# A change to a kernel

A Trainium2 kernel in raw Bass. Each change is traced through the code before it is run; then its result is given, and at the end why.

## The inputs

From the reference program:

~~~python
kernel_name = 'mk_adj_resnorm_d2_adj_256_c15996'
_drawn_inputs = setup_inputs
def setup_inputs(seed: int = 0):
    np.random.seed(seed)
    _w = jnp.asarray
    def _rec_inputs():
        import jax
        import jax.numpy as jnp
        _gk = jax.random.key(seed)
        x = 7.22e-05 + 1 * jax.random.normal(jax.random.fold_in(_gk, 1), (16, 1024, 256), jnp.float32)
        _a = jax.random.bernoulli(jax.random.fold_in(_gk, 2), 0.00390625, (16, 1024, 1024))
        _a = jnp.logical_or(_a, jnp.swapaxes(_a, -1, -2))
        _a = jnp.logical_or(_a, jnp.eye(1024, dtype=bool))
        adj = _a.astype(jnp.int32)
        return x, adj
    x, adj = _rec_inputs()
    def _L0_gnn_setup():
        import jax, jax.numpy as jnp
        import numpy as np
        B, S, D = (64, 512, 256)
        def _leaky(x):
            return jnp.where(x >= 0, x, 0.2 * x)
        key = jax.random.key(seed)
        k = jax.random.split(key, 6)
        stdv = 1.0 / np.sqrt(D)
        return {'hidden': jax.random.normal(k[0], (B, S, D), dtype=jnp.float32), 'adj': jax.random.randint(k[1], (B, S, S), 0, 5, dtype=jnp.int32), 'a0': jax.random.uniform(k[2], (D, 1), jnp.float32, -stdv, stdv), 'a1': jax.random.uniform(k[3], (D, 1), jnp.float32, -stdv, stdv), 'a2': jax.random.uniform(k[4], (D, 1), jnp.float32, -stdv, stdv), 'a3': jax.random.uniform(k[5], (D, 1), jnp.float32, -stdv, stdv), 'bias': jnp.zeros((D,), dtype=jnp.float32)}
    _L0_gnn_all = _L0_gnn_setup()
    _L0_gnn_in = {k: v for k, v in _L0_gnn_all.items() if k in ('a0', 'a1', 'a2', 'a3', 'bias', )}
    del _L0_gnn_all
    def _L1_gnn_setup():
        import jax, jax.numpy as jnp
        import numpy as np
        ALPHA = 0.2
        key = jax.random.key(seed)
        k1, k2, k3, k4 = jax.random.split(key, 4)
        B, N, F_IN, F_OUT = (4, 4096, 256, 256)
        h = jax.random.normal(k1, (B, N, F_IN), dtype=jnp.float32)
        adj = jax.random.randint(k2, (B, N, N), 0, 2, dtype=jnp.int32)
        std_W = 1.414 * np.sqrt(2.0 / (F_IN + F_OUT))
        W = jax.random.normal(k3, (F_IN, F_OUT), dtype=jnp.float32) * std_W
        std_a = 1.414 * np.sqrt(2.0 / (1 + 2 * F_OUT))
        a = jax.random.normal(k4, (1, 2 * F_OUT), dtype=jnp.float32) * std_a
        return {'h': h, 'adj': adj, 'W': W, 'a': a}
    _L1_gnn_all = _L1_gnn_setup()
    _L1_gnn_in = {k: v for k, v in _L1_gnn_all.items() if k in ('W', 'a', )}
    del _L1_gnn_all
    return {
        "x": x,
        "adj": adj,
        "L0_gnn_a0": _L0_gnn_in["a0"],
        "L0_gnn_a1": _L0_gnn_in["a1"],
        "L0_gnn_a2": _L0_gnn_in["a2"],
        "L0_gnn_a3": _L0_gnn_in["a3"],
        "L0_gnn_bias": _L0_gnn_in["bias"],
        "L1_gnn_W": _L1_gnn_in["W"],
        "L1_gnn_a": _L1_gnn_in["a"],
    }
def setup_inputs(seed=0):
    import zlib
    import numpy as np
    out = dict(_drawn_inputs(seed))
    spreads = {'L0_gnn_bias': (0.0, 0.1)}
    factors = {}
    for name, (base, spread) in spreads.items():
        noise = np.random.default_rng([zlib.crc32(name.encode()), seed]).standard_normal(out[name].shape)
        drawn = base * np.exp(spread * noise) if base else spread * noise
        out[name] = jnp.asarray(drawn.astype(out[name].dtype))
    for name, factor in factors.items():
        out[name] = (out[name] * factor).astype(out[name].dtype)
    return out
~~~

## The kernel

This version passes the check below. Parts that the changes do not touch are left out, as marked.

~~~python
import numpy as np
import concourse.bass as bass
from concourse import mybir
from contextlib import ExitStack
P = 128
FP32 = mybir.dt.float32
FP32R = mybir.dt.float32r
BF16 = mybir.dt.bfloat16
INT32 = mybir.dt.int32
ALU = mybir.AluOpType
ACT = mybir.ActivationFunctionType
AX = mybir.AxisListType
SLOPE = 0.2
EPS = 1e-5
RANGE_MAX = 40.0
LEAST_ROWSUM = 1e-30
class Signals:
    def __init__(self, sem, tag, general):
        self.x_loaded = sem(tag + "x_loaded")
        self.adj_loaded = [sem(tag + f"adj_loaded{i}") for i in range(4)]
        self.out_stored = [sem(tag + f"out_stored{i}") for i in range(1 if general else 8)]
        self.xT = sem(tag + "xT")
        self.xT_hi = sem(tag + "xT_hi")
        self.xT_lo = sem(tag + "xT_lo")
        self.h_hi = sem(tag + "h_hi")
        self.h_lo = sem(tag + "h_lo")
        self.xb = sem(tag + "xb")
        self.logits = sem(tag + "logits")
        self.scaled = sem(tag + "scaled")
        self.leaky = sem(tag + "leaky")
        self.tanh = sem(tag + "tanh")
        if general:
            self.codes = sem(tag + "codes")
        if general:
            self.codes_kept = sem(tag + "codes_kept")
        else:
            self.codes_turned = [sem(tag + f"codes_turned{i}") for i in range(4)]
        self.mask0 = sem(tag + "mask0")
        self.hi0 = sem(tag + "hi0")
        self.lo0 = sem(tag + "lo0")
        self.agg0 = sem(tag + "agg0")
        self.resid0 = sem(tag + "resid0")
        self.stats0 = sem(tag + "stats0")
        self.moments0 = sem(tag + "moments0")
        self.var0 = sem(tag + "var0")
        self.rstd0 = sem(tag + "rstd0")
        self.x1 = sem(tag + "x1")
        self.x1T = sem(tag + "x1T")
        self.x1T_kept = sem(tag + "x1T_kept")
        self.proj = sem(tag + "proj")
        self.sd = sem(tag + "sd")
        self.scale = sem(tag + "scale")
        self.H = sem(tag + "H")
        self.ones = sem(tag + "ones")
        self.squares = sem(tag + "squares")
        self.range_seen = sem(tag + "range_seen")
        self.E = sem(tag + "E")
        self.spread = sem(tag + "spread")
        self.G = sem(tag + "G")
        self.mask1 = sem(tag + "mask1")
        self.agg1 = sem(tag + "agg1")
        self.rowsum = sem(tag + "rowsum")
        self.rinv = sem(tag + "rinv")
        self.elu_exp = sem(tag + "elu_exp")
        self.relu = sem(tag + "relu")
        self.elu = sem(tag + "elu")
        self.resid1 = sem(tag + "resid1")
        self.stats1 = sem(tag + "stats1")
        self.moments1 = sem(tag + "moments1")
        self.var1 = sem(tag + "var1")
        self.rstd1 = sem(tag + "rstd1")
        self.shift1 = sem(tag + "shift1")
        self.y = sem(tag + "y")
        if general:
            self.plus1 = sem(tag + "plus1")
            self.gx = sem(tag + "gx")
            self.g_hi = sem(tag + "g_hi")
            self.g_lo = sem(tag + "g_lo")
# ... lines 79 to 82 left out
            self.exp1 = sem(tag + "exp1")
        else:
            self.codes_watched = sem(tag + "codes_watched")
            self.watch_kept = sem(tag + "watch_kept")
            self.mirror = sem(tag + "mirror")
            self.mirror_used = sem(tag + "mirror_used")
def two_graph_layers(nc, x, adj, a0, a1, a2, a3, bias, W, a, out):
    B, N, D = x.shape
    NT = N // P
    KD = D // P
    HC = D + 2
    KINDS = 4
    XT_STEP = {2: 0, 3: 1, 4: 2, 5: 3}
    EDGE = NT // 2
    SLOT1 = [4, 5, 0, 1, 2, 3, 4, 5]
    ROWS = [7, 6, 5, 0, 1, 2, 3, 4]
    CHUNKS = []
    for J in ROWS:
        n = NT - J
        cut = J + (n + 1) // 2 if n > 4 else NT
        CHUNKS.append((J, J, cut))
        if cut < NT:
            CHUNKS.append((J, cut, NT))
    NCH = len(CHUNKS)
    ROW_END = {J: max(k for k in range(NCH) if CHUNKS[k][0] == J) + 1 for J in ROWS}
    MIRRORS = []
    for t in range(NT):
        for j in range(t + 1, NT, 4):
            MIRRORS.append((t, j, min(j + 4, NT)))
    NM = len(MIRRORS)
    x_v = x.rearrange("b (t p) d -> b p t d", p=P)
    adj_v = adj.rearrange("b (t p) j -> b t p j", p=P)
    out_v = out.rearrange("b (t p) d -> b t p d", p=P)
    ctx = ExitStack()
    with ctx:
        def sb(name, shape, dt=FP32):
            return ctx.enter_context(nc.sbuf_tensor(name, shape, dt))
        def bank(name):
            return ctx.enter_context(nc.psum_tensor(name, [P, 512], FP32))
        def sem(name):
            return ctx.enter_context(nc.semaphore(name))
        ident = sb("ident", [P, P])
        ident_bf = sb("ident_bf", [P, P], BF16)
        ones_col = sb("ones_col", [P, 1])
        neg_half = sb("neg_half", [P, 1])
        eps_col = sb("eps_col", [P, 1])
        a_col = sb("a_col", [P, KINDS, KD])
        bias_bc = sb("bias_bc", [P, D])
        W_ext = sb("W_ext", [P, KD, HC])
        x_raw = sb("x_raw", [P, NT, D])
        xb = sb("xb", [P, NT, D])
        h_hi = sb("h_hi", [P, NT, D], FP32R)
        h_lo = sb("h_lo", [P, NT, D], FP32R)
        hT_hi = sb("hT_hi", [P, KD, N], FP32R)
        hT_lo = sb("hT_lo", [P, KD, N], FP32R)
        gT_hi = sb("gT_hi", [P, KD, N], FP32R)
        gT_lo = sb("gT_lo", [P, KD, N], FP32R)
        score = sb("score", [P, NT // 2, N + N // 2])
        code_nat = sb("code_nat", [P, 4, N], BF16)
        codeT = sb("codeT", [P, NT, N], BF16)
        watch_junk = sb("watch_junk", [P, N], BF16)
        watch_sum = sb("watch_sum", [P, NT])
        watch_max = sb("watch_max", [P, NT])
        coef = sb("coef", [P, 6, N])
        coef_hi = sb("coef_hi", [P, 4, NT, P], FP32R)
        coef_lo = sb("coef_lo", [P, 4, NT, P], FP32R)
        resid = sb("resid", [P, 2, D])
        stats = sb("stats", [P, 2, 6])
        moments = sb("moments", [P, 2, 2])
        var_eps = sb("var_eps", [P, 2, 1])
        rstd = sb("rstd", [P, 2, 1])
        neg_mean = sb("neg_mean", [P, 2, 1])
        shift = sb("shift", [P, 2, 1])
        zero_col = sb("zero_col", [P, 1])
        x1 = sb("x1", [P, NT, D])
        x1T = sb("x1T", [P, 2, KD, P])
        H = sb("H", [P, NT, HC])
        sd = sb("sd", [P, NT, 2])
        sd_sq = sb("sd_sq", [P, NT, 2])
        watch_range = sb("watch_range", [P, NT, 2])
        scale_col = sb("scale_col", [P, NT])
        E_col = sb("E_col", [P, NT])
        g_col = sb("g_col", [P, NT])
        rowsum = sb("rowsum", [P, 2, 1])
        rinv = sb("rinv", [P, 2, 1])
        eluE = sb("eluE", [P, 2, D])
        reluP = sb("reluP", [P, 2, D])
        flag_parts = sb("flag_parts", [P, 3])
        flag_f = sb("flag_f", [P, 1])
        flag_i = sb("flag_i", [1, 1], INT32)
        lg_bank = [bank(f"lg_bank{i}") for i in range(2)]
        acc_bank = [bank(f"acc_bank{i}") for i in range(2)]
        tr_bank = [bank(f"tr_bank{i}") for i in range(2)]
        xt_bank = bank("xt_bank")
        hh_bank = bank("hh_bank")
        a_bc = score[:, 3, 0:2 * D]
        gx = score[:, 1, 0:KD * P].rearrange("p (c i) -> p c i", c=KD)
        G_row = score[:, 2, 0:N]
        spread_bank = hh_bank[:, 512 - P:512]
        F = Signals(sem, "f_", False)
        GEN = Signals(sem, "g_", True)
        weights_loaded = sem("weights_loaded")
        ident_made = sem("ident_made")
        consts_made = sem("consts_made")
        setup_step = sem("setup_step")
        weights_ready = sem("weights_ready")
        dve_past = sem("dve_past")
        sp_past = sem("sp_past")
        flag_step = sem("flag_step")
        flag_summed = sem("flag_summed")
        flag_ready = sem("flag_ready")
        N_WEIGHT_DMAS = KINDS + 3
        LAST = B - 1
        def f32(ap):
            return ap.bitcast(FP32)
        def score_at(J, c0, c1):
            if J < NT // 2:
                return score[:, J, c0 * P:c1 * P]
            return score[:, J - NT // 2, (c0 + NT // 2) * P:(c1 + NT // 2) * P]
        def blocks(ap):
            return ap.rearrange("p (j i) -> p j i", i=P)
        block = ctx.enter_context(nc.Block())
        @block.sync
        def _(sp):
            for k, ak in enumerate((a0, a1, a2, a3)):
                with nc.allow_non_contiguous_dma(reason="one column of 256 values"):
                    sp.dma_start(a_col[:, k, :], ak.rearrange("(c p) o -> p (c o)", p=P)).then_inc(weights_loaded, 16)
            sp.dma_start(W_ext[:, :, 0:D], W.rearrange("(c p) o -> p c o", p=P)).then_inc(weights_loaded, 16)
            sp.dma_start(bias_bc[:, :], bias.partition_broadcast(P)).then_inc(weights_loaded, 16)
            sp.dma_start(a_bc[:, :], a[0, :].partition_broadcast(P)).then_inc(weights_loaded, 16)
            def load_x(S, b):
                sp.dma_start(x_raw[:, :, :], x_v[b, :, :, :]).then_inc(S.x_loaded, 16)
            def store(S, b, t):
                sp.wait_ge(S.y, NT * b + t + 1)
                sp.sem_inc(sp_past, 1)
                sp.dma_start(out_v[b, t, :, :], x1[:, t, :]).then_inc(S.out_stored[t if S is F else 0], 16)
            def turn_codes(b, t, first):
                sp.wait_ge(F.adj_loaded[t % 4], 32 * b + 16 * (t // 4) + 16)
                sp.sem_inc(sp_past, 1)
                if not first:
                    for made in (F.mask1, F.codes_watched):
                        sp.wait_ge(made, NT * (b - 1) + t + 1)
                        sp.sem_inc(sp_past, 1)
                sp.dma_start_transpose(codeT[:, t, :].rearrange("p (j i) -> p j i", i=P),
                                       code_nat[:, t % 4, :]).then_inc(F.codes_turned[t % 4], 16)
            def graph(b, loads, nxt=True):
                if nxt:
                    for t in range(NT):
                        turn_codes(b + 1, t, False)
                for t in range(NT):
                    if loads and t == 2:
                        for made, count in ((F.xb, NT * b + 2 * NT), (F.xT, 4 * b + 8), (F.h_lo, 4 * b + 8)):
                            sp.wait_ge(made, count)
                            sp.sem_inc(sp_past, 1)
                        load_x(F, b + 2)
                    store(F, b, t)
            load_x(F, 0)
            sp.wait_ge(F.h_lo, 4)
            sp.wait_ge(F.xb, NT)
            sp.wait_ge(F.xT, 4)
            sp.sem_inc(sp_past, 1)
            load_x(F, 1)
            for t in range(NT):
                turn_codes(0, t, True)
            with sp.Fori(0, LAST - 1) as b:
                graph(b, True)
            graph(LAST - 1, False)
            graph(LAST, False, False)
            for s in F.out_stored:
                sp.wait_ge(s, 16 * B)
            sp.wait_ge(flag_ready, 1)
            flag = sp.value_load(flag_i[0:1, 0:1], min_val=0, max_val=512)
            with sp.If(flag > 0):
                with sp.Fori(0, B) as b:
                    load_x(GEN, b)
                    for t in range(NT):
                        store(GEN, b, t)
                    sp.wait_ge(GEN.out_stored[0], 16 * NT * (b + 1))
                    sp.sem_inc(sp_past, 1)
        @block.gpsimd
        def _(pool):
            nc.gpsimd.memset(ident[:, :], 0.0).then_inc(ident_made, 1)
            nc.gpsimd.memset(ident_bf[:, :], 0.0).then_inc(ident_made, 1)
            nc.gpsimd.memset(ones_col[:, :], 1.0).then_inc(consts_made, 1)
            nc.gpsimd.memset(neg_half[:, :], -0.5).then_inc(consts_made, 1)
            nc.gpsimd.memset(eps_col[:, :], EPS).then_inc(consts_made, 1)
            nc.gpsimd.memset(zero_col[:, :], 0.0).then_inc(consts_made, 1)
            pool.wait_ge(ident_made, 2)
            for m in (ident, ident_bf):
                nc.gpsimd.affine_select(out=m[:, :], in_=m[:, :], compare_op=ALU.not_equal, fill=1.0, base=0,
                                        pattern=[[-1, P]], channel_multiplier=1).then_inc(ident_made, 1)
            def load_adj(S, b, t, first):
                if not first:
                    if S is F:
                        pool.wait_ge(F.codes_turned[t % 4], 32 * b + 16 * (t // 4))
                    else:
                        pool.wait_ge(S.codes, NT * b + t - 3)
                pool.dma_start(code_nat[:, t % 4, :], adj_v[b, t, :, :]).then_inc(S.adj_loaded[t % 4], 16)
            def low_x(S, b, c):
                pool.wait_ge(S.h_hi, 4 * b + c + 1)
                nc.gpsimd.tensor_tensor(h_lo[:, 2 * c:2 * c + 2, :], x_raw[:, 2 * c:2 * c + 2, :],
                                        f32(h_hi[:, 2 * c:2 * c + 2, :]), ALU.subtract).then_inc(S.h_lo, 1)
            def add_bias(S, b, t):
                nc.gpsimd.tensor_tensor(xb[:, t, :], x_raw[:, t, :], bias_bc[:, :], ALU.add).then_inc(S.xb, 1)
            def low0(S, b, t):
                pool.wait_ge(S.hi0, NT * b + t + 1)
                nc.gpsimd.tensor_tensor(coef_lo[:, t % 4, :, :], blocks(coef[:, t % 4, :]),
                                        f32(coef_hi[:, t % 4, :, :]), ALU.subtract).then_inc(S.lo0, 1)
            def power0(S, b, t):
                pool.wait_ge(S.moments0, NT * b + t + 1)
                nc.gpsimd.tensor_tensor(var_eps[:, t % 2, :], moments[:, t % 2, 1:2], eps_col[:, :],
                                        ALU.add).then_inc(S.var0, 1)
                pool.wait_ge(S.var0, NT * b + t + 1)
                nc.gpsimd.tensor_tensor(rstd[:, t % 2, :], var_eps[:, t % 2, :], neg_half[:, :],
                                        ALU.pow).then_inc(S.rstd0, 1)
            def power1(S, b, t):
                pool.wait_ge(S.moments1, NT * b + t + 1)
                nc.gpsimd.tensor_tensor(neg_mean[:, t % 2, :], zero_col[:, :], moments[:, t % 2, 0:1], ALU.subtract)
                nc.gpsimd.tensor_tensor(var_eps[:, t % 2, :], moments[:, t % 2, 1:2], eps_col[:, :],
                                        ALU.add).then_inc(S.var1, 1)
                pool.wait_ge(S.var1, NT * b + t + 1)
                nc.gpsimd.tensor_tensor(rstd[:, t % 2, :], var_eps[:, t % 2, :], neg_half[:, :],
                                        ALU.pow).then_inc(S.rstd1, 1)
                pool.wait_ge(S.rstd1, NT * b + t + 1)
                nc.gpsimd.tensor_tensor(shift[:, t % 2, :], neg_mean[:, t % 2, :], rstd[:, t % 2, :],
                                        ALU.mult).then_inc(S.shift1, 1)
            def pair(b, t):
                if t == 0:
                    pool.wait_ge(GEN.E, NT * b + NT)
                    pool.wait_ge(GEN.G, NT * b + NT)
                s_b = G_row[:, t * P:(t + 1) * P].unsqueeze(1).broadcast_to([P, NT, P])
                d_b = E_col[:, :].unsqueeze(2).broadcast_to([P, NT, P])
                nc.gpsimd.tensor_tensor(blocks(coef[:, SLOT1[t], :]), s_b, d_b, ALU.add).then_inc(GEN.pair, 1)
            def next_bias(b, u):
                pool.wait_ge(F.resid0, NT * b + u + 1)
                add_bias(F, b + 1, u)
            def graph(b, prev, nxt):
                for t in range(NT + 1):
                    if t >= 1:
                        power0(F, b, t - 1)
                    if prev and t == 1:
                        power1(F, b - 1, NT - 1)
                    if nxt and t >= 2:
                        if t == 2:
                            pool.wait_ge(F.x_loaded, 16 * (b + 2))
                        next_bias(b, t - 2)
                    if 1 <= t and t + 3 < NT:
                        low0(F, b, t + 3)
                    if nxt and t >= 5:
                        load_adj(F, b + 1, t - 5, False)
                if nxt:
                    next_bias(b, NT - 1)
                    for t in range(4, 7):
                        load_adj(F, b + 1, t, False)
                    low_x(F, b + 1, 0)
                for t in range(NT + 1):
                    if t >= 2:
                        power1(F, b, t - 2)
                    if nxt:
                        if t == 0:
                            for c in range(1, 4):
                                low_x(F, b + 1, c)
                        if t == 2:
                            load_adj(F, b + 1, 7, False)
                    if t + 3 >= NT and nxt:
                        low0(F, b + 1, t + 3 - NT)
            pool.wait_ge(consts_made, 4)
            pool.wait_ge(F.x_loaded, 16)
            pool.wait_ge(weights_loaded, 16 * N_WEIGHT_DMAS)
            for t in range(4):
                load_adj(F, 0, t, True)
            for t in range(NT):
                add_bias(F, 0, t)
            for c in range(4):
                low_x(F, 0, c)
            for t in range(4, NT):
                load_adj(F, 0, t, False)
            for t in range(4):
                low0(F, 0, t)
            graph(0, False, True)
            with pool.Fori(1, LAST) as b:
                graph(b, True, True)
            graph(LAST, True, False)
            power1(F, LAST, NT - 1)
            pool.wait_ge(flag_ready, 1)
            flag = pool.value_load(flag_i[0:1, 0:1], min_val=0, max_val=512)
            with pool.If(flag > 0):
                with pool.Fori(0, B) as b:
                    pool.wait_ge(GEN.x_loaded, 16 * b + 16)
                    for t in range(NT):
                        add_bias(GEN, b, t)
                    for c in range(4):
                        low_x(GEN, b, c)
                    for t in range(NT):
                        load_adj(GEN, b, t, t < 4)
                        low0(GEN, b, t)
                        power0(GEN, b, t)
                    for t in range(NT):
                        pair(b, t)
                        power1(GEN, b, t)
                    pool.wait_ge(GEN.out_stored[0], 16 * NT * (b + 1))
        @block.scalar
        def _(act):
            def high_xT(S, b, c, general):
                act.wait_ge(S.xT, 4 * b + c + 1)
                if not general:
                    if not isinstance(b, int) or b > 0:
                        act.wait_ge(S.logits, NCH * b)
                cols = slice((NT - 2 * c - 2) * P, (NT - 2 * c) * P)
                xt = lg_bank[c % 2][:, :].rearrange("p (c i) -> p c i", c=KD)
                ins = nc.scalar.activation(hT_hi[:, :, cols], xt, ACT.Copy)
                if not general:
                    for dt in range(KD):
                        ins = nc.scalar.activation(gT_hi[:, dt, cols], xt[:, dt, :], ACT.Copy,
                                                   scale=a_col[:, 0, dt:dt + 1])
                ins.then_inc(S.xT_hi, 1)
            def high_x(S, b, c):
                if c == 0:
                    act.wait_ge(S.x_loaded, 16 * b + 16)
                    if S is F and (not isinstance(b, int) or b > 0):
                        act.wait_ge(S.agg0, NT * b)
                nc.scalar.activation(h_hi[:, 2 * c:2 * c + 2, :], x_raw[:, 2 * c:2 * c + 2, :],
                                     ACT.Copy).then_inc(S.h_hi, 1)
            def scale_scores(b, k):
                J, c0, c1 = CHUNKS[k]
                act.wait_ge(F.logits, NCH * b + k + 1)
                if k == 0:
                    if isinstance(b, int) and b == 0:
                        act.wait_ge(weights_ready, 1)
                    else:
                        act.wait_ge(F.mask0, NT * b)
                nc.scalar.activation(score_at(J, c0, c1), lg_bank[k % 2][:, 0:(c1 - c0) * P], ACT.Copy,
                                     scale=SLOPE).then_inc(F.scaled, 1)
            def scale_row(b, J):
                for k in range(NCH):
                    if CHUNKS[k][0] == J:
                        scale_scores(b, k)
            def tanh_row(b, J):
                act.wait_ge(F.leaky, NCH * b + ROW_END[J])
                nc.scalar.activation(score_at(J, J, NT), score_at(J, J, NT), ACT.Tanh,
                                     scale=0.5).then_inc(F.tanh, 1)
            def keep_codes(S, b, t):
                act.wait_ge(S.codes, NT * b + t + 1)
                nc.scalar.activation(codeT[:, t, :], tr_bank[t % 2][:, :].bitcast(BF16),
                                     ACT.Copy).then_inc(S.codes_kept, 1)
            def watch_codes(b, t):
                act.wait_ge(F.codes_turned[t % 4], 32 * b + 16 * (t // 4) + 16)
                if t == 0 and not (isinstance(b, int) and b == 0):
                    act.wait_ge(F.watch_kept, b)
                if not (isinstance(b, int) and b == 0 and t == 0):
                    act.wait_ge(F.codes_watched, NT * b + t)
                nc.scalar.activation(watch_junk[:, :], codeT[:, t, :], ACT.Square, bias=neg_half[:, :],
                                     accum_out=watch_sum[:, t:t + 1]).then_inc(F.codes_watched, 1)
            def high0(S, b, t, prev):
                act.wait_ge(S.mask0, NT * b + t + 1)
                if t >= 4:
                    act.wait_ge(S.agg0, NT * b + t - 3)
                elif prev:
                    act.wait_ge(S.agg0, NT * b + t - 3)
                nc.scalar.activation(coef_hi[:, t % 4, :, :], blocks(coef[:, t % 4, :]),
                                     ACT.Copy).then_inc(S.hi0, 1)
            def keep_x1T(S, b, t, prev):
                act.wait_ge(S.x1T, NT * b + t + 1)
                if t >= 2 or prev:
                    act.wait_ge(S.proj, NT * b + t - 1)
                nc.scalar.activation(x1T[:, t % 2, :, :],
                                     xt_bank[:, 0:D].rearrange("p (c i) -> p c i", c=KD),
                                     ACT.Copy).then_inc(S.x1T_kept, 1)
            def keep_G(b, t):
                nc.scalar.activation(G_row[:, t * P:(t + 1) * P], spread_bank, ACT.Copy).then_inc(GEN.G, 1)
            def keep_H(S, b, t, prev, general):
                act.wait_ge(S.proj, NT * b + t + 1)
                if prev and t == 0:
                    act.wait_ge(S.agg1, NT * b)
                nc.scalar.activation(scale_col[:, t:t + 1], hh_bank[:, D:D + 1], ACT.Exp,
                                     scale=0.0 if general else -SLOPE).then_inc(S.scale, 1)
                nc.scalar.activation(E_col[:, t:t + 1], hh_bank[:, D:D + 1], ACT.Copy if general else ACT.Exp,
                                     scale=1.0 if general else SLOPE - 1.0).then_inc(S.E, 1)
                if not general:
                    nc.scalar.activation(g_col[:, t:t + 1], hh_bank[:, D + 1:D + 2], ACT.Exp,
                                         scale=1.0 - SLOPE).then_inc(F.G, 1)
                elif t >= 1:
                    keep_G(b, t - 1)
                nc.scalar.activation(sd[:, t, :], hh_bank[:, D:D + 2], ACT.Copy).then_inc(S.sd, 1)
                act.wait_ge(S.scale, NT * b + t + 1)
                nc.scalar.activation(H[:, t, 0:D], hh_bank[:, 0:D], ACT.Copy,
                                     scale=scale_col[:, t:t + 1]).then_inc(S.H, 1)
            def ends_H(S, b):
                nc.scalar.activation(H[:, :, D], scale_col[:, :], ACT.Copy).then_inc(S.ones, 1)
            def last_G(b):
                act.wait_ge(GEN.spread, b + 1)
                keep_G(b, NT - 1)
            def elu_parts(S, b, t):
                act.wait_ge(S.rinv, NT * b + t + 1)
                if t >= 2 or S is F and (not isinstance(b, int) or b > 0):
                    act.wait_ge(S.elu, NT * b + t - 1)
                nc.scalar.activation(eluE[:, t % 2, :], acc_bank[t % 2][:, 0:D], ACT.Exp,
                                     scale=rinv[:, t % 2, :]).then_inc(S.elu_exp, 1)
                nc.scalar.activation(reluP[:, t % 2, :], acc_bank[t % 2][:, 0:D], ACT.Relu,
                                     scale=rinv[:, t % 2, :]).then_inc(S.relu, 1)
            def norm1(S, b, t):
                act.wait_ge(S.shift1, NT * b + t + 1)
                nc.scalar.activation(x1[:, t, :], resid[:, t % 2, :], ACT.Identity, bias=shift[:, t % 2, :],
                                     scale=rstd[:, t % 2, :]).then_inc(S.y, 1)
            def graph(b, prev, nxt):
                for t in range(NT + 1):
                    if t >= 3:
                        keep_H(F, b, t - 3, prev, False)
                    if t >= 2:
                        keep_x1T(F, b, t - 2, prev)
                    if nxt and t in XT_STEP:
                        high_xT(F, b + 1, XT_STEP[t], False)
                    if t < 6:
                        watch_codes(b, t)
                    if 1 <= t and t + 3 < NT:
                        high0(F, b, t + 3, prev)
                    if t == 1 and prev:
                        norm1(F, b - 1, NT - 1)
                    if nxt and 6 <= t:
                        scale_scores(b + 1, t - 6)
                    if t in (6, 7):
                        watch_codes(b, t)
                keep_H(F, b, 6, prev, False)
                keep_x1T(F, b, 7, prev)
                if nxt:
                    scale_scores(b + 1, 3)
                if nxt:
                    scale_scores(b + 1, 4)
                keep_H(F, b, 7, prev, False)
                ends_H(F, b)
                if nxt:
                    scale_scores(b + 1, 5)
                if nxt:
                    scale_scores(b + 1, 6)
                if nxt:
                    scale_scores(b + 1, 7)
                    high_x(F, b + 1, 0)
                    high_x(F, b + 1, 1)
                for t in range(NT + 1):
                    if t >= 1:
                        elu_parts(F, b, t - 1)
                    if nxt and t == 0:
                        scale_scores(b + 1, 8)
                    if nxt and 1 <= t < 3:
                        tanh_row(b + 1, t - 1)
                        scale_row(b + 1, 2 + t)
                    if t + 3 >= NT and nxt:
                        high0(F, b + 1, t + 3 - NT, True)
                    if nxt:
                        if t == 0:
                            high_x(F, b + 1, 2)
                            high_x(F, b + 1, 3)
                        if 3 <= t:
                            tanh_row(b + 1, t - 1)
                    if t >= 2:
                        norm1(F, b, t - 2)
# ... lines 539 to 585 left out
        def _(dve):
# ... lines 587 to 592 left out
            steps = 4
            for which, col in ((1, D), (0, D + 1)):
                for dt in range(KD):
                    nc.vector.tensor_tensor(reluP[:, 0, :], W_ext[:, dt, 0:D], a_bc[:, which * D:(which + 1) * D],
                                            ALU.mult).then_inc(setup_step, 1)
                    dve.wait_ge(setup_step, steps + 1)
                    ins = nc.vector.tensor_reduce(W_ext[:, dt, col:col + 1], reluP[:, 0, :], AX.X, ALU.add)
                    steps += 2
                    if which == 0 and dt == KD - 1:
                        ins.then_inc(weights_ready, 1)
                    else:
                        ins.then_inc(setup_step, 1)
                        dve.wait_ge(setup_step, steps)
            def low_xT(S, b, c, general):
                dve.wait_ge(S.xT_hi, 4 * b + c + 1)
                cols = slice((NT - 2 * c - 2) * P, (NT - 2 * c) * P)
                xt = lg_bank[c % 2][:, :].rearrange("p (c i) -> p c i", c=KD)
                ins = nc.vector.tensor_tensor(hT_lo[:, :, cols], xt, f32(hT_hi[:, :, cols]), ALU.subtract)
                if not general:
                    for dt in range(KD):
                        ins = nc.vector.scalar_tensor_tensor(gT_lo[:, dt, cols], xt[:, dt, :],
                                                             a_col[:, 0, dt:dt + 1], f32(gT_hi[:, dt, cols]),
                                                             ALU.mult, ALU.subtract)
                ins.then_inc(S.xT_lo, 1)
            def leaky_scores(b, k):
                J, c0, c1 = CHUNKS[k]
                dve.wait_ge(F.scaled, NCH * b + k + 1)
                nc.vector.tensor_tensor(score_at(J, c0, c1), lg_bank[k % 2][:, 0:(c1 - c0) * P],
                                        score_at(J, c0, c1), ALU.max).then_inc(F.leaky, 1)
            def leaky_row(b, J):
                for k in range(NCH):
                    if CHUNKS[k][0] == J:
                        leaky_scores(b, k)
            def keep_watch(b, prev):
                dve.wait_ge(F.codes_watched, NT * b + NT)
                if prev:
                    dve.wait_ge(F.watch_kept, b)
                nc.vector.tensor_tensor(watch_max[:, :], watch_max[:, :], watch_sum[:, :],
                                        ALU.max).then_inc(F.watch_kept, 1)
            def mask0_below(b, t, prev):
                dve.wait_ge(F.tanh, NT * b + t + 1)
                dve.wait_ge(F.codes_turned[t % 4], 32 * b + 16 * (t // 4) + 16)
                if t >= 4:
                    dve.wait_ge(F.lo0, NT * b + t - 3)
                elif prev:
                    dve.wait_ge(F.agg1, NT * b + t - 5)
                for m, (tt, j0, j1) in enumerate(MIRRORS):
                    if tt == t:
                        dve.wait_ge(F.mirror, NM * b + m + 1)
                        nc.vector.scalar_tensor_tensor(
                            coef[:, t % 4, j0 * P:j1 * P], tr_bank[m % 2][:, 0:(j1 - j0) * P], 1.0,
                            codeT[:, t, j0 * P:j1 * P], ALU.add, ALU.mult).then_inc(F.mirror_used, 1)
            def mask0_rest(b, t):
                for j0, j1 in ((0, min(t + 1, NT // 2)), (NT // 2, t + 1)):
                    if j0 < j1:
                        at = t * P + j0 * P
                        ins = nc.vector.scalar_tensor_tensor(
                            blocks(coef[:, t % 4, j0 * P:j1 * P]), score[:, 0:j1 - j0, at:at + P], 1.0,
                            blocks(codeT[:, t, j0 * P:j1 * P]), ALU.add, ALU.mult)
                ins.then_inc(F.mask0, 1)
            def residual0(S, b, t, prev):
                if t >= 2:
                    dve.wait_ge(S.x1, NT * b + t - 1)
                elif prev:
                    dve.wait_ge(S.y, NT * b + t - 1)
                dve.wait_ge(S.agg0, NT * b + t + 1)
                if t == 0:
                    dve.wait_ge(S.xb, NT * b + NT)
                nc.vector.scalar_tensor_tensor(resid[:, t % 2, :], acc_bank[t % 2][:, 0:D], 0.5, xb[:, t, :],
                                               ALU.mult, ALU.add).then_inc(S.resid0, 1)
            def stats0(S, b, t):
                dve.wait_ge(S.resid0, NT * b + t + 1)
                nc.vector.bn_stats(stats[:, t % 2, :], resid[:, t % 2, :]).then_inc(S.stats0, 1)
            def moments0(S, b, t):
                dve.wait_ge(S.stats0, NT * b + t + 1)
                dve.sem_inc(dve_past, 1)
                nc.vector.bn_aggr(moments[:, t % 2, :], stats[:, t % 2, :]).then_inc(S.moments0, 1)
            def norm0(S, b, t, prev):
                dve.wait_ge(S.rstd0, NT * b + t + 1)
                if prev:
                    dve.wait_ge(S.out_stored[t], 16 * b)
                nc.vector.tensor_scalar(x1[:, t, :], resid[:, t % 2, :], moments[:, t % 2, 0:1],
                                        rstd[:, t % 2, :], ALU.subtract, ALU.mult).then_inc(S.x1, 1)
            def watch_sd(S, b, prev):
                if prev:
                    dve.wait_ge(S.range_seen, b)
                dve.wait_ge(S.sd, NT * b + NT)
                nc.vector.tensor_tensor(sd_sq[:, :, :], sd[:, :, :], sd[:, :, :], ALU.mult).then_inc(S.squares, 1)
                dve.wait_ge(S.squares, b + 1)
                nc.vector.tensor_tensor(watch_range[:, :, :], watch_range[:, :, :], sd_sq[:, :, :],
                                        ALU.max).then_inc(S.range_seen, 1)
            def mask1_pair(b, t, prev, j0=0, j1=NT):
                dve.wait_ge(F.E, NT * b + j1)
                dve.wait_ge(F.spread, NT * b + (4 if t < 4 else NT))
                if t == 0 and prev:
                    dve.wait_ge(F.agg1, NT * b)
# ... lines 689 to 700 left out
            def row_inverse(S, b, t, prev):
                if t >= 2 or prev:
                    dve.wait_ge(S.rinv, NT * b + t - 1)
                dve.wait_ge(S.agg1, NT * b + t + 1)
                if S is F:
                    nc.vector.tensor_scalar(rowsum[:, t % 2, :], acc_bank[t % 2][:, D:D + 1], LEAST_ROWSUM, None,
                                            ALU.max).then_inc(S.rowsum, 1)
                    dve.wait_ge(S.rowsum, NT * b + t + 1)
                else:
                    nc.vector.tensor_scalar(rowsum[:, t % 2, :], acc_bank[t % 2][:, D:D + 1], 0.0, None,
                                            ALU.is_equal).then_inc(S.rowsum, 1)
# ... lines 712 to 716 left out
            def residual1(S, b, t):
                if t >= 2:
                    dve.wait_ge(S.y, NT * b + t - 1)
                else:
                    dve.wait_ge(S.x1, NT * b + t + 7)
                dve.wait_ge(S.relu, NT * b + t + 1)
                nc.vector.scalar_tensor_tensor(reluP[:, t % 2, :], eluE[:, t % 2, :], 1.0, reluP[:, t % 2, :],
                                               ALU.min, ALU.add).then_inc(S.elu, 1)
                dve.wait_ge(S.elu, NT * b + t + 1)
                nc.vector.scalar_tensor_tensor(resid[:, t % 2, :], reluP[:, t % 2, :], -1.0, x1[:, t, :],
                                               ALU.add, ALU.add).then_inc(S.resid1, 1)
            def stats1(S, b, t):
                dve.wait_ge(S.resid1, NT * b + t + 1)
                nc.vector.bn_stats(stats[:, t % 2, :], resid[:, t % 2, :]).then_inc(S.stats1, 1)
            def moments1(S, b, t):
                dve.wait_ge(S.stats1, NT * b + t + 1)
                dve.sem_inc(dve_past, 1)
                nc.vector.bn_aggr(moments[:, t % 2, :], stats[:, t % 2, :]).then_inc(S.moments1, 1)
            def graph(b, prev, nxt):
                for t in range(NT + 1):
                    if t >= 1:
                        residual0(F, b, t - 1, prev)
                    if 1 <= t < 3:
                        mask0_below(b, t + 3, prev)
                    if t >= 1:
                        stats0(F, b, t - 1)
                    if t >= 1:
                        moments0(F, b, t - 1)
                    if 3 <= t and t + 3 < NT:
                        mask0_below(b, t + 3, prev)
                    if 1 <= t and t + 3 < NT:
                        mask0_rest(b, t + 3)
                    if t == 7:
                        mask1_pair(b, 0, prev, 0, EDGE)
                    if t == 8:
                        mask1_pair(b, 2, prev, 0, EDGE)
                    if nxt and t == 5:
                        low_xT(F, b + 1, XT_STEP[t], False)
                    if t >= 1:
                        norm0(F, b, t - 1, prev)
                    if nxt and t < 5 and t in XT_STEP:
                        low_xT(F, b + 1, XT_STEP[t], False)
                    if nxt and 6 <= t:
                        leaky_scores(b + 1, t - 6)
                if nxt:
                    leaky_scores(b + 1, 3)
                if nxt:
                    leaky_scores(b + 1, 4)
                mask1_pair(b, 0, prev, EDGE, NT)
                watch_sd(F, b, prev)
                if nxt:
                    leaky_scores(b + 1, 5)
                mask1_pair(b, 2, prev, EDGE, NT)
                if nxt:
                    leaky_scores(b + 1, 6)
                keep_watch(b, prev)
                for t in range(NT + 1):
                    if t >= 1:
                        row_inverse(F, b, t - 1, prev)
                    if t < 2:
                        mask1_pair(b, 2 * t + 4, prev)
                    if nxt and t == 1:
                        leaky_row(b + 1, 3)
                    if t + 3 >= NT and nxt:
                        mask0_below(b + 1, t + 3 - NT, True)
                        mask0_rest(b + 1, t + 3 - NT)
                    if t >= 1:
                        residual1(F, b, t - 1)
                        stats1(F, b, t - 1)
                        moments1(F, b, t - 1)
                    if nxt and t in (0, 2):
                        leaky_row(b + 1, 2 + t)
# ... lines 789 to 815 left out
            with dve.If(flag > 0):
                with dve.Fori(0, B) as b:
                    for c in range(4):
                        low_xT(GEN, b, c, True)
                    for t in range(NT):
# ... lines 821 to 827 left out
                        for k in range(KINDS):
# ... lines 829 to 850 left out
                            if k == 0:
                                dve.wait_ge(GEN.codes_kept, NT * b + t + 1)
                                if t >= 4:
                                    dve.wait_ge(GEN.lo0, NT * b + t - 3)
                            dst = coef[:, t % 4, :] if k == 0 else score[:, 0, 0:N]
                            nc.vector.scalar_tensor_tensor(dst, codeT[:, t, :], float(k + 1), score[:, 0, 0:N],
                                                           ALU.is_equal, ALU.mult).then_inc(GEN.picked, 1)
                            dve.wait_ge(GEN.picked, n + 1)
                            if k:
                                ins = nc.vector.tensor_tensor(coef[:, t % 4, :], coef[:, t % 4, :],
                                                              score[:, 0, 0:N], ALU.add)
                                ins.then_inc(GEN.mask0 if k == KINDS - 1 else GEN.summed, 1)
                                if k < KINDS - 1:
                                    dve.wait_ge(GEN.summed, 2 * (NT * b + t) + k)
# ... lines 865 to 883 left out
        def _(pe):
            def split_products(dst, lhs_hi, lhs_lo, rhs_hi, rhs_lo, first, last):
                nc.tensor.matmul(dst, lhs_hi, rhs_hi, start=first, stop=False)
                nc.tensor.matmul(dst, lhs_hi, rhs_lo, start=False, stop=False)
                return nc.tensor.matmul(dst, lhs_lo, rhs_hi, start=False, stop=last)
            def transpose_x(S, b, c):
                for i in range(2):
                    for dt in range(KD):
                        ins = nc.tensor.transpose(lg_bank[c % 2][:, (2 * dt + i) * P:(2 * dt + i + 1) * P],
                                                  x_raw[:, NT - 2 * c - 2 + i, dt * P:(dt + 1) * P], ident[:, :])
                ins.then_inc(S.xT, 1)
            def scores(b, J):
                for k in range(NCH):
                    if CHUNKS[k][0] == J:
                        scores_chunk(b, k)
            def scores_chunk(b, k):
                J, c0, c1 = CHUNKS[k]
                if not (isinstance(b, int) and b == 0 and k < 2):
                    pe.wait_ge(F.leaky, NCH * b + k - 1)
                dst = lg_bank[k % 2][:, 0:(c1 - c0) * P]
                for dt in range(KD):
                    rows = slice(J * P, (J + 1) * P)
                    cols = slice(c0 * P, c1 * P)
                    ins = split_products(dst, gT_hi[:, dt, rows], gT_lo[:, dt, rows], hT_hi[:, dt, cols],
                                         hT_lo[:, dt, cols], dt == 0, dt == KD - 1)
                ins.then_inc(F.logits, 1)
            def transpose_codes(S, b, t):
                pe.wait_ge(S.adj_loaded[t % 4], 32 * b + 16 * (t // 4) + 16)
                bank_bf = tr_bank[t % 2][:, :].bitcast(BF16)
                for J in range(NT):
                    ins = nc.tensor.transpose(bank_bf[:, J * P:(J + 1) * P],
                                              code_nat[:, t % 4, J * P:(J + 1) * P], ident_bf[:, :])
                ins.then_inc(S.codes, 1)
            def mirror(b, t):
# ... lines 918 to 929 left out
            def aggregate0(S, b, t, prev):
                pe.wait_ge(S.lo0, NT * b + t + 1)
                if t == 0:
                    pe.wait_ge(S.h_lo, 4 * b + 4)
                if t >= 2:
                    pe.wait_ge(S.resid0, NT * b + t - 1)
                elif prev:
                    pe.wait_ge(S.relu, NT * b + t - 1)
                for J in range(NT):
                    ins = split_products(acc_bank[t % 2][:, 0:D], coef_hi[:, t % 4, J, :], coef_lo[:, t % 4, J, :],
                                         h_hi[:, J, :], h_lo[:, J, :], J == 0, J == NT - 1)
                ins.then_inc(S.agg0, 1)
            def transpose_x1(S, b, t):
                pe.wait_ge(S.x1, NT * b + t + 1)
                for dt in range(KD):
                    ins = nc.tensor.transpose(xt_bank[:, dt * P:(dt + 1) * P], x1[:, t, dt * P:(dt + 1) * P],
                                              ident[:, :])
                ins.then_inc(S.x1T, 1)
            def spread_G(b, t):
                if t == 0:
                    pe.wait_ge(F.mirror_used, NM * b + NM)
                pe.wait_ge(F.G, NT * b + t + 1)
                nc.tensor.transpose(tr_bank[t // 4][:, t % 4 * P:(t % 4 + 1) * P],
                                    g_col[:, t:t + 1].broadcast_to([P, P]), ident[:, :]).then_inc(F.spread, 1)
            def spread_s(b, t):
                pe.wait_ge(GEN.sd, NT * b + t + 1)
                return nc.tensor.transpose(spread_bank, sd[:, t, 1:2].broadcast_to([P, P]), ident[:, :])
            def project(S, b, t, prev):
                pe.wait_ge(S.x1T_kept, NT * b + t + 1)
                if t >= 1 or prev:
                    pe.wait_ge(S.H, NT * b + t)
                if S is GEN and t >= 1:
                    spread_s(b, t - 1)
                for dt in range(KD):
                    ins = nc.tensor.matmul(hh_bank[:, 0:HC], x1T[:, t % 2, dt, :], W_ext[:, dt, :],
                                           start=dt == 0, stop=dt == KD - 1)
                ins.then_inc(S.proj, 1)
            def spread_last(b):
                pe.wait_ge(GEN.H, NT * b + NT)
                spread_s(b, NT - 1).then_inc(GEN.spread, 1)
            def aggregate1(S, b, t):
# ... lines 971 to 974 left out
                if t >= 2:
                    pe.wait_ge(S.relu, NT * b + t - 1)
                else:
                    pe.wait_ge(S.resid0, NT * b + t + 7)
                for J in range(NT):
# ... lines 980 to 982 left out
            def graph(b, prev, nxt):
                for t in range(NT):
# ... lines 985 to 1009 left out
                    if nxt and 5 <= t < 7:
                        if t == 5:
                            pe.wait_ge(F.xT_lo, 4 * (b + 1) + 3)
                        else:
                            pe.wait_ge(F.xT_lo, 4 * (b + 1) + 4)
                        scores_chunk(b + 1, t - 5)
# ... lines 1016 to 1100 left out
_INS = ["x", "adj", "L0_gnn_a0", "L0_gnn_a1", "L0_gnn_a2", "L0_gnn_a3", "L0_gnn_bias", "L1_gnn_W", "L1_gnn_a"]
def kernel(**inputs):
# ... lines 1103 to 1106 left out
    for name in _INS:
        v = np.ascontiguousarray(inputs[name])
        arrays["in_" + name] = v
        args.append(nc.dram_tensor("in_" + name, v.shape, mybir.dt.from_np(v.dtype), kind="ExternalInput").ap())
    shape = inputs["x"].shape
    out = nc.dram_tensor("out_0", shape, FP32, kind="ExternalOutput").ap()
# ... lines 1113 to 1116 left out
~~~

## The check

Each version is built for the chip and then run in the instruction-level simulator with its race detector on. The run must end, and the outputs must be finite and agree with the reference within bounds. A version can fail by a data race, a semaphore race, a deadlock, NaN or inf, wrong values, a read of memory that it has not written, or a refusal by the build. The simulator fills memory that was never written with NaN and refuses most reads of bytes that still belong to an earlier tile. The race detector takes semaphore waits and drains, with what follows from them, as order. Queue order serves between TensorE's matmuls and transposes, except in the row-tile case below; on another engine it does not order a compute instruction's write after an earlier compute instruction's read, whatever the distance. It also counts as data races, when nothing orders them, two engines on one PSUM bank and 32-partition quadrant, reads included; two matmuls from different row tiles of one tiling mode into one bank and quadrant; and two Pool instructions in which different Q7 cores both read or both write the same 16 partitions, the cores being counted from each operand's start partition. A wait on an engine's compute instruction covers its earlier compute instructions. Most reads of SBUF or PSUM bytes last written under another tensor's name are refused, padding included.

## Change 1, to the kernel above

~~~diff
--- before.py
+++ after.py
@@ -17,7 +17,7 @@
 class Signals:
     def __init__(self, sem, tag, general):
         self.x_loaded = sem(tag + "x_loaded")
-        self.adj_loaded = [sem(tag + f"adj_loaded{i}") for i in range(4)]
+        self.adj_loaded = [sem(tag + f"adj_loaded{i}") for i in range(4 if general else 8)]
         self.out_stored = [sem(tag + f"out_stored{i}") for i in range(1 if general else 8)]
         self.xT = sem(tag + "xT")
         self.xT_hi = sem(tag + "xT_hi")
@@ -34,7 +34,7 @@
         if general:
             self.codes_kept = sem(tag + "codes_kept")
         else:
-            self.codes_turned = [sem(tag + f"codes_turned{i}") for i in range(4)]
+            self.codes_turned = [sem(tag + f"codes_turned{i}") for i in range(8)]
         self.mask0 = sem(tag + "mask0")
         self.hi0 = sem(tag + "hi0")
         self.lo0 = sem(tag + "lo0")
@@ -138,7 +138,7 @@
         gT_hi = sb("gT_hi", [P, KD, N], FP32R)
         gT_lo = sb("gT_lo", [P, KD, N], FP32R)
         score = sb("score", [P, NT // 2, N + N // 2])
-        code_nat = sb("code_nat", [P, 4, N], BF16)
+        code_nat = sb("code_nat", [P, NT, N], BF16)
         codeT = sb("codeT", [P, NT, N], BF16)
         watch_junk = sb("watch_junk", [P, N], BF16)
         watch_sum = sb("watch_sum", [P, NT])
@@ -217,14 +217,14 @@
                 sp.sem_inc(sp_past, 1)
                 sp.dma_start(out_v[b, t, :, :], x1[:, t, :]).then_inc(S.out_stored[t if S is F else 0], 16)
             def turn_codes(b, t, first):
-                sp.wait_ge(F.adj_loaded[t % 4], 32 * b + 16 * (t // 4) + 16)
+                sp.wait_ge(F.adj_loaded[t], 16 * b + 16)
                 sp.sem_inc(sp_past, 1)
                 if not first:
                     for made in (F.mask1, F.codes_watched):
                         sp.wait_ge(made, NT * (b - 1) + t + 1)
                         sp.sem_inc(sp_past, 1)
                 sp.dma_start_transpose(codeT[:, t, :].rearrange("p (j i) -> p j i", i=P),
-                                       code_nat[:, t % 4, :]).then_inc(F.codes_turned[t % 4], 16)
+                                       code_nat[:, t, :]).then_inc(F.codes_turned[t], 16)
             def graph(b, loads, nxt=True):
                 if nxt:
                     for t in range(NT):
@@ -274,10 +274,11 @@
             def load_adj(S, b, t, first):
                 if not first:
                     if S is F:
-                        pool.wait_ge(F.codes_turned[t % 4], 32 * b + 16 * (t // 4))
+                        pool.wait_ge(F.codes_turned[t], 16 * b)
                     else:
                         pool.wait_ge(S.codes, NT * b + t - 3)
-                pool.dma_start(code_nat[:, t % 4, :], adj_v[b, t, :, :]).then_inc(S.adj_loaded[t % 4], 16)
+                i = t if S is F else t % 4
+                pool.dma_start(code_nat[:, i, :], adj_v[b, t, :, :]).then_inc(S.adj_loaded[i], 16)
             def low_x(S, b, c):
                 pool.wait_ge(S.h_hi, 4 * b + c + 1)
                 nc.gpsimd.tensor_tensor(h_lo[:, 2 * c:2 * c + 2, :], x_raw[:, 2 * c:2 * c + 2, :],
@@ -329,11 +330,10 @@
                     if 1 <= t and t + 3 < NT:
                         low0(F, b, t + 3)
                     if nxt and t >= 5:
-                        load_adj(F, b + 1, t - 5, False)
+                        load_adj(F, b + 1, 2 * t - 10, False)
+                        load_adj(F, b + 1, 2 * t - 9, False)
                 if nxt:
                     next_bias(b, NT - 1)
-                    for t in range(4, 7):
-                        load_adj(F, b + 1, t, False)
                     low_x(F, b + 1, 0)
                 for t in range(NT + 1):
                     if t >= 2:
@@ -342,21 +342,17 @@
                         if t == 0:
                             for c in range(1, 4):
                                 low_x(F, b + 1, c)
-                        if t == 2:
-                            load_adj(F, b + 1, 7, False)
                     if t + 3 >= NT and nxt:
                         low0(F, b + 1, t + 3 - NT)
             pool.wait_ge(consts_made, 4)
             pool.wait_ge(F.x_loaded, 16)
             pool.wait_ge(weights_loaded, 16 * N_WEIGHT_DMAS)
-            for t in range(4):
+            for t in range(NT):
                 load_adj(F, 0, t, True)
             for t in range(NT):
                 add_bias(F, 0, t)
             for c in range(4):
                 low_x(F, 0, c)
-            for t in range(4, NT):
-                load_adj(F, 0, t, False)
             for t in range(4):
                 low0(F, 0, t)
             graph(0, False, True)
@@ -426,7 +422,7 @@
                 nc.scalar.activation(codeT[:, t, :], tr_bank[t % 2][:, :].bitcast(BF16),
                                      ACT.Copy).then_inc(S.codes_kept, 1)
             def watch_codes(b, t):
-                act.wait_ge(F.codes_turned[t % 4], 32 * b + 16 * (t // 4) + 16)
+                act.wait_ge(F.codes_turned[t], 16 * b + 16)
                 if t == 0 and not (isinstance(b, int) and b == 0):
                     act.wait_ge(F.watch_kept, b)
                 if not (isinstance(b, int) and b == 0 and t == 0):
@@ -631,7 +627,7 @@
                                         ALU.max).then_inc(F.watch_kept, 1)
             def mask0_below(b, t, prev):
                 dve.wait_ge(F.tanh, NT * b + t + 1)
-                dve.wait_ge(F.codes_turned[t % 4], 32 * b + 16 * (t // 4) + 16)
+                dve.wait_ge(F.codes_turned[t], 16 * b + 16)
                 if t >= 4:
                     dve.wait_ge(F.lo0, NT * b + t - 3)
                 elif prev:
~~~

### Trace

1. The diff, hunk by hunk.
 - `adj_loaded`: 8 semaphores for F, 4 for GEN. `codes_turned`: 8 for F.
 - `code_nat`: `[P, 4, N]` to `[P, NT, N]` BF16.
 - `turn_codes`: waits `F.adj_loaded[t] >= 16*b+16`, reads slot `t`, increments `codes_turned[t]`.
 - `load_adj`: F waits `codes_turned[t] >= 16*b` and writes slot `t`; GEN keeps `t % 4`.
 - Pool `graph`: loads `2t-10` and `2t-9` at t = 5..8; the loads of 4..6 after the loop and of 7 at t = 2 are removed.
 - Pool prologue: all eight loads come first; the later loop for 4..7 is removed.
 - `watch_codes` and `mask0_below`: wait `codes_turned[t] >= 16*b+16`.

2. Space, bytes per partition. `code_nat` is 8*1024*2 = 16384, up 8192.
 - Up to `W_ext`: 512+256+12+32+1024+2064 = 3900.
 - `x_raw`, `xb`, `h_hi`, `h_lo`: 32768, giving 36668. The four hT/gT buffers: 32768, giving 69436.
 - `score` 24576 gives 94012; `code_nat` 110396; `codeT` 126780; `watch_junk` 128828; two watch columns 128892.
 - `coef` 24576 gives 153468; `coef_hi` and `coef_lo` 186236; `resid` 188284; small statistics and `zero_col` (100) 188384.
 - `x1` 196576; `x1T` 198624; `H` 8256 gives 206880; the sd trio 207072; three columns 207168; `rowsum`, `rinv` 207184; `eluE`, `reluP` 211280; flags 211300.
 The Trainium skill's SBUF page gives about 208 KiB usable, so about 1,500 are spare. Rounding each small tensor to 32 bytes adds about 380; rounding to 64 adds roughly 1050. Both fit, though narrowly; the exact padding is not printed.

3. Semaphore count. Common to both sets: 47. F adds 8+8+8+4 = 28, so 75. GEN comes to about 63 (four of its lines are left out), and about 12 are global. Near 150 against the 256 on the core, of which some are reserved.

4. Does an F slot get overwritten while its transpose still reads it? First trip: `load_adj(F, 0, t, True)` writes slots 0..7, each once, with no earlier reader. Graph 1, t = 0: Pool waits `codes_turned[0] >= 16`, the full count of transpose (0, 0), then writes slot 0. Middle, graph 8, t = 6: the wait is `16*8 = 128`, the eighth transpose of slot 6. Last, graph 15: 240. The DMA page says only the full 16 shows that all data landed; each semaphore has one DMA in flight, so a multiple of 16 is complete. The wait covers the reuse.

5. Can another increment satisfy an `adj_loaded` or `codes_turned` wait? `adj_loaded[t]` goes from 16b+16 to 16b+32 only by load (b+1, t), which Pool issues after `codes_turned[t] >= 16(b+1)`; that transpose follows SP's wait on `adj_loaded[t]`. `codes_turned[t]` rises again only by transpose (b+1, t), which follows `mask1` and `codes_watched` of (b, t). ACT's wait precedes `codes_watched`, and DVE's wait in `mask0_below` precedes its `mask1` work for the same tile. Pool's wait precedes the load on which that next transpose depends. All three waiters are ordered.

6. Are all tiles loaded once per graph? At t = 5, 6, 7, 8 the pairs are 0/1, 2/3, 4/5, 6/7. `range(NT + 1)` reaches 8, so eight loads occur, under `nxt`. Graph 15 is loaded during graph 14 inside `pool.Fori(1, LAST)`. Prologue plus graphs 0..14 give 16 loads per slot, matching SP's transposes (0 before its loop, then b+1 = 1..15).

7. Could the earlier loads block Pool? At graph b, t = 8, the wait is for transpose (b, 7). `power0(F, b, 7)` has just waited `moments0`, which follows `agg0` of tile 7, `mask0` of tile 7, and DVE's wait on `codes_turned[7]`. At t = 5, tiles 0 and 1 are older than the already consumed `power0(b, 4)`. So every wait is already met on arrival, and the loads no longer depend on transposes of b+1. In the prologue the eight loads have no waits. SP transposes 0..7 of graph 0 after `h_lo >= 4`, `xb >= NT` and `xT >= 4`; Pool reaches `low_x` without needing a transpose. The cycle candidates do not exist.

8. The removed Pool waits also gave order: the old loads 4..7 waited for transposes of b+1, which implied `mask1` and `codes_watched` of b. Does anything after them rely on that?
 - `low_x(F, b+1, c)` overwrites `h_lo`, read by `aggregate0(b)`. It waits `h_hi`; `high_x` at c = 0 waits `agg0 >= NT*(b+1)`, so all readers are finished.
 - `low0(F, b+1, t)` overwrites `coef_lo[t]`. It waits `hi0`, and `high0` waits `agg0 >= NT*(b+1)+t-3`, which is tile t+4 of graph b.
 - `power1(b, t)` waits `moments1`; reuse of `resid`, `var_eps`, `neg_mean` and `rstd` is chained through `y` or `x1` in `residual1` and `residual0`.
 - `next_bias` waits `resid0` of the same tile before writing `xb`.
 Each has its own chain.

9. Removed prologue waits: `low0` for tiles 0..3 waits `hi0`, hence `mask0`, hence `codes_turned`. `add_bias` and `low_x` touch only first-use buffers, behind `x_loaded` and `weights_loaded`.

10. Does an earlier load make `codeT` be overwritten too soon? `turn_codes` still waits `mask1` and `codes_watched` at `NT*(b-1)+t+1` before writing tile t. `mask0` readers are earlier on DVE than `mask1` for that tile. Where `mask1` is incremented lies partly in left-out `mask1_pair` lines, but that count is untouched and never depended on load time.

11. The GEN path. `load_adj(GEN)` uses slots 0..3 and four semaphores; `transpose_codes` waits `S.adj_loaded[t % 4] >= 32*b+16*(t//4)+16`, consistent with it. GEN's unwaited first loads follow `flag_ready`, read after graph 15's watching; its slots were then transposed long before. If `transpose_codes` were called with F it would mismatch, yet `S.codes` exists only under `general`, so it cannot be.

12. DMA legality. The load still casts int32 to bf16 from the Pool queue, as the DMA page requires of casts. The transpose is issued from SP on 2-byte data with 128 partitions; slot offsets are t*2048, multiples of 32, on an unchanged base. All transposes share the SP stream, so no second transposing stream arises. Eight loads in flight, about nine descriptors per engine each at 16 bytes, stay small against the ring.

13. Left-out lines in `mirror`, `mask1_pair`, `aggregate1` and `graph` could mention the old counts; no printed line does. Weighing everything: the riskiest new access is the Pool DMA into `code_nat[:, t, :]` for the next graph, closed by `pool.wait_ge(F.codes_turned[t], 16 * b)`. The remaining risk is the space margin of about 1.5 KiB. No fault was found, so the version is expected to pass.

Verdict before the run: it passes the check (chance of passing: 88 in 100).

### Result

The version passed the check. It also gave the right result on a Trainium2 chip.

## Why change 1 passed

A near version failed with a semaphore race:

~~~text
SemaphoreRace: DVE (I-2601) waits for semaphore $127 f_codes_turned0 >= 16, which can be met by SP (I-67) (incremented it to 16) and also by SP (I-79) (incremented it to 32): on hardware the wait may pass after either.
~~~

From that version to this one:

~~~diff
--- before.py
+++ after.py
@@ -35,5 +35,5 @@
             self.codes_kept = sem(tag + "codes_kept")
         else:
-            self.codes_turned = [sem(tag + f"codes_turned{i}") for i in range(4)]
+            self.codes_turned = [sem(tag + f"codes_turned{i}") for i in range(8)]
         self.mask0 = sem(tag + "mask0")
         self.hi0 = sem(tag + "hi0")
@@ -225,5 +225,5 @@
                         sp.sem_inc(sp_past, 1)
                 sp.dma_start_transpose(codeT[:, t, :].rearrange("p (j i) -> p j i", i=P),
-                                       code_nat[:, t, :]).then_inc(F.codes_turned[t % 4], 16)
+                                       code_nat[:, t, :]).then_inc(F.codes_turned[t], 16)
             def graph(b, loads, nxt=True):
                 if nxt:
@@ -275,5 +275,5 @@
                 if not first:
                     if S is F:
-                        pool.wait_ge(F.codes_turned[t % 4], 32 * b + 16 * (t // 4) - 16)
+                        pool.wait_ge(F.codes_turned[t], 16 * b)
                     else:
                         pool.wait_ge(S.codes, NT * b + t - 3)
@@ -423,5 +423,5 @@
                                      ACT.Copy).then_inc(S.codes_kept, 1)
             def watch_codes(b, t):
-                act.wait_ge(F.codes_turned[t % 4], 32 * b + 16 * (t // 4) + 16)
+                act.wait_ge(F.codes_turned[t], 16 * b + 16)
                 if t == 0 and not (isinstance(b, int) and b == 0):
                     act.wait_ge(F.watch_kept, b)
@@ -628,5 +628,5 @@
             def mask0_below(b, t, prev):
                 dve.wait_ge(F.tanh, NT * b + t + 1)
-                dve.wait_ge(F.codes_turned[t % 4], 32 * b + 16 * (t // 4) + 16)
+                dve.wait_ge(F.codes_turned[t], 16 * b + 16)
                 if t >= 4:
                     dve.wait_ge(F.lo0, NT * b + t - 3)
~~~

Code eight deep lets SP transpose tiles 0 to 7 of graph 0 with no transpose waiting for an earlier one. The likeliest break is therefore the completion semaphore. `.then_inc(F.codes_turned[t], 16)` gives each tile its own, and its next increment, for (b+1, t), sits behind `for made in (F.mask1, F.codes_watched)`. A waiter at `16 * b + 16` has one transpose that can satisfy it.

The near version also had eight slots, but kept `F.codes_turned[t % 4]` with four semaphores. Tiles 0 and 4 of graph 0 both increment semaphore 0, to 16 and to 32. Nothing puts the second behind the completion of the first, as the loads of graph 0 wait for no transpose. So DVE's `32 * b + 16 * (t // 4) + 16`, 16 for tile 0, could be met by either, which the message states of SP I-67 and I-79. The message does not print tile numbers; 0 and 4 are the likely pair from the indices.

The original kernel shared semaphores safely: `pool.wait_ge(F.codes_turned[t % 4], 32 * b + 16 * (t // 4))` held the load of tile 4, and so its transpose, until transpose 0 had finished.

The deciding rule is in the message, and the Trainium skill's DMA page agrees: two DMAs in flight need separate semaphores where a wait counts only one of them, as partial completions of one fill the count of the other.

The trace in hindsight. The forecast was right. Step 5 decided it: it showed for SP, Pool, ACT and DVE that no later increment can meet a wait, which is what the near version's message turns on. Step 4 supplied the one-DMA-per-semaphore fact. Step 3 says "about 12 are global"; the code prints ten, so the total is near 148 and the conclusion stands. The byte total of 211300 recounts correctly. The result settles the space margin, whose padding was unprinted. It also settles, for the simulator's check, the doubts resting on left-out lines in steps 10 and 13, and for step 3's four unseen GEN lines. Step 12's descriptor count was an estimate; the right result on the chip is consistent with it.

To carry over. When a buffer's slots are doubled so that more DMAs can be in flight, check that each completion semaphore still has one DMA in flight, or that each wait on it counts all those in flight, because the old slot-reuse wait may have been what kept two DMAs on a shared semaphore apart.
